# A change to a kernel

A Trainium2 kernel in Tile for eight cores. Each change is traced through the code before it is run; then its result is given, and at the end why.

## The inputs

From the reference program:

~~~python
kernel_name = 'mk_adj_resnorm_d1_adj_r2_60206b'
_drawn_inputs = setup_float32
def setup_float32(seed: int=0):
    np.random.seed(seed)
    _w = jnp.asarray
    def _rec_inputs():
        import jax
        import jax.numpy as jnp
        _gk = jax.random.key(0)
        x = 7.22e-05 + 1 * jax.random.normal(jax.random.fold_in(_gk, 1), (128, 128, 256), jnp.float32)
        _a = jax.random.bernoulli(jax.random.fold_in(_gk, 2), 0.125, (128, 128, 128))
        _a = jnp.logical_or(_a, jnp.swapaxes(_a, -1, -2))
        _a = jnp.logical_or(_a, jnp.eye(128, dtype=bool))
        _af = _a.astype(jnp.float32)
        _af = _af * jax.random.uniform(jax.random.fold_in(_gk, 3), (128, 128, 128), jnp.float32, 0.05, 1)
        adj = _af
        return (x, adj)
    x, adj = _rec_inputs()
    def _L0_gnn_setup():
        import jax, jax.numpy as jnp
        import numpy as np
        EPS_LN = 1e-05
        def hypergraph_conv(x, adj, W, b):
            N, C, _ = adj.shape
            H = (adj != 0).astype(x.dtype)
            w = adj.reshape(N, -1)[:, :C]
            xw = jnp.einsum('ncd,hd->nch', x, W)
            Dn = jnp.einsum('nce,ne->nc', H, w)
            Dn = jnp.where(Dn > 0, 1.0 / Dn, 0.0)
            Be = H.sum(axis=1)
            Be = jnp.where(Be > 0, 1.0 / Be, 0.0)
            m = Be[:, :, None] * jnp.einsum('nce,nch->neh', H, xw)
            out = Dn[:, :, None] * jnp.einsum('nce,neh->nch', H, m)
            return out + b
        def layer_norm(x, g, b):
            mu = jnp.mean(x, axis=-1, keepdims=True)
            var = jnp.var(x, axis=-1, keepdims=True)
            return (x - mu) * jax.lax.rsqrt(var + EPS_LN) * g + b
        key = jax.random.key(0)
        ks = jax.random.split(key, 4)
        N, C, Din, Dh, Dout = (16, 512, 256, 512, 256)
        x = jax.random.normal(ks[0], (N, C, Din), dtype=jnp.float32)
        adj = jax.random.uniform(ks[1], (N, C, C), dtype=jnp.float32, minval=0.1, maxval=1.0)
        W1 = jax.random.normal(ks[2], (Dh, Din), dtype=jnp.float32) * (1.0 / np.sqrt(Din))
        b1 = jnp.zeros((Dh,), dtype=jnp.float32)
        gamma = jnp.ones((Dh,), dtype=jnp.float32)
        beta = jnp.zeros((Dh,), dtype=jnp.float32)
        W2 = jax.random.normal(ks[3], (Dout, Dh), dtype=jnp.float32) * (1.0 / np.sqrt(Dh))
        b2 = jnp.zeros((Dout,), dtype=jnp.float32)
        return {'x': x, 'adj': adj, 'W1': W1, 'b1': b1, 'gamma': gamma, 'beta': beta, 'W2': W2, 'b2': b2}
    _L0_gnn_all = _L0_gnn_setup()
    _L0_gnn_in = {k: v for k, v in _L0_gnn_all.items() if k in ('W1', 'b1', 'gamma', 'beta', 'W2', 'b2')}
    del _L0_gnn_all
    return {'x': x, 'adj': adj, 'L0_gnn_W1': _L0_gnn_in['W1'], 'L0_gnn_b1': _L0_gnn_in['b1'], 'L0_gnn_gamma': _L0_gnn_in['gamma'], 'L0_gnn_beta': _L0_gnn_in['beta'], 'L0_gnn_W2': _L0_gnn_in['W2'], 'L0_gnn_b2': _L0_gnn_in['b2']}
def setup_float32(seed=0):
    import zlib
    import numpy as np
    out = dict(_drawn_inputs(seed))
    spreads = {'L0_gnn_b1': (0.0, 0.1),
     'L0_gnn_gamma': (1.0, 0.2),
     'L0_gnn_beta': (0.0, 0.1),
     'L0_gnn_b2': (0.0, 0.545)}
    factors = {}
    for name, (base, spread) in spreads.items():
        noise = np.random.default_rng([zlib.crc32(name.encode()), seed]).standard_normal(out[name].shape)
        drawn = base * np.exp(spread * noise) if base else spread * noise
        out[name] = jnp.asarray(drawn.astype(out[name].dtype))
    for name, factor in factors.items():
        out[name] = (out[name] * factor).astype(out[name].dtype)
    return out
def setup_inputs():
    return {k: jnp.asarray(v).astype(jnp.bfloat16) for k, v in setup_float32(0).items()}
~~~

## The kernel

This version passes the check below.

~~~python
from concourse import bass, mybir
from concourse.libnrt import ArmIdentity, get_dma_mask_from_physical
import contextlib
AF = mybir.ActivationFunctionType
ALU = mybir.AluOpType
BF = mybir.dt.bfloat16
F32 = mybir.dt.float32
ENG = mybir.EngineType
NCORE = 8
NG = 16
C = 128
D = 256
HID = 512
G = 2
NGR = NG // G
EPS = 1e-5
PIECES = [(0, 1), (2, 3), (4, 5), (6,), (7,)]
def input_shard_spec():
    axes = ("core_a", "core_b", "hbm")
    return {"x": (axes, None, None), "adj": (axes, None, None)}
class Op:
    def __init__(self, name, alts, deps, prio, opens=None, frees=None):
        self.name, self.alts, self.deps, self.prio = name, alts, deps, prio
        self.opens, self.frees = opens, frees
        self.start = self.end = self.eng = None
LAT = {"pe": 200, "act": 140, "dve": 130, "pool": 170, "load": 0}
TICK = 3413
class PeClock:
    def __init__(self):
        self.cols = {}
    def rate(self, t):
        k = int(t // TICK)
        if self.cols.get(k - 1, 0) < 3060:
            return 0.833
        return 0.513 if self.cols.get(k - 2, 0) >= 3060 else 0.417
    def run(self, t, shape):
        for n, cols in shape:
            for _ in range(n):
                t += max(cols * self.rate(t), 26)
                k = int(t // TICK)
                self.cols[k] = self.cols.get(k, 0) + cols
        return t
    def dur(self, t, shape):
        r = self.rate(t)
        return sum(n * max(cols * r, 26) for n, cols in shape)
def plan(ops, banks, slack, bias):
    free = {"pe": 0, "act": 0, "dve": 0, "pool": 0}
    slots = {k: [0] * n for k, n in banks.items()}
    held = {}
    clock = PeClock()
    users = {}
    need = {}
    ready = []
    def at(op):
        e0 = next(iter(op.alts))
        return max([d.end + (0 if e0 == "pe" and d.eng == "pe" else LAT[d.eng]) for d in op.deps] or [0])
    for op in ops:
        need[op] = sum(d.end is None for d in op.deps)
        for d in op.deps:
            if d.end is None:
                users.setdefault(d, []).append(op)
        if not need[op]:
            ready.append((op, at(op)))
    order = []
    while ready:
        cand = []
        for op, t0 in ready:
            t = t0
            if op.opens:
                q = slots[op.opens[0]]
                if not q:
                    continue
                t = max(t, min(q))
            best = None
            for e, (dur, _) in op.alts.items():
                s = max(t, free[e])
                f = s + (clock.dur(s, dur) if e == "pe" else dur) + bias.get((op.name, e), 0)
                if best is None or f < best[0]:
                    best = (f, s, e)
            cand.append((best[1], op.prio, best[2], op))
        first = min(c[0] for c in cand)
        t, _, e, op = min((c for c in cand if c[0] <= first + slack), key=lambda c: c[1])
        dur = op.alts[e][0]
        op.eng, op.start = e, t
        op.end = clock.run(t, dur) if e == "pe" else t + dur
        free[e] = op.end
        if op.opens:
            q = slots[op.opens[0]]
            q.remove(min(q))
            held[op.opens[1]] = op.opens[0]
        if op.frees:
            slots[held.pop(op.frees)].append(op.end + LAT[e])
        ready = [c for c in ready if c[0] is not op]
        order.append(op)
        for u in users.get(op, []):
            need[u] -= 1
            if not need[u]:
                ready.append((u, at(u)))
    order.sort(key=lambda o: o.start)
    return order
def kernel(tc, ins, outs):
    nc = tc.nc
    x, adj = ins["x"], ins["adj"]
    W1, b1 = ins["L0_gnn_W1"], ins["L0_gnn_b1"]
    gamma, beta = ins["L0_gnn_gamma"], ins["L0_gnn_beta"]
    W2, b2 = ins["L0_gnn_W2"], ins["L0_gnn_b2"]
    out = outs[0]
    is0 = nc.sync.partition_id() == 0
    with contextlib.ExitStack() as st:
        const = st.enter_context(tc.tile_pool(name="const", bufs=1))
        work = st.enter_context(tc.tile_pool(name="work", bufs=3))
        ps = st.enter_context(tc.tile_pool(name="ps", bufs=1, space=bass.MemoryType.PSUM))
        recv = [const.tile([128, NCORE, G * len(p), D], BF, name=f"recv{k}") for k, p in enumerate(PIECES)]
        osb = [const.tile([128, G * len(p), D], BF, name=f"osb{k}") for k, p in enumerate(PIECES)]
        cc = st.enter_context(tc.collective(
            replica_groups=[list(range(NCORE))],
            shared_outs=[r[:] for r in recv], sems=len(PIECES)))
        adj_sb = const.tile([128, NG, C], BF, name="adj_sb")
        x_sb = const.tile([128, NG, D], BF, name="x_sb")
        wrow = const.tile([NG, C], BF, name="wrow")
        prow = const.tile([12, 128], BF, name="prow")
        W1_sb = const.tile([128, 4, D], BF, name="W1_sb")
        W2_sb = const.tile([128, 2, HID], BF, name="W2_sb")
        b2bc = const.tile([128, D], BF, name="b2bc")
        b2h = const.tile([128, D], BF, name="b2h")
        gbc = const.tile([128, HID], BF, name="gbc")
        def load(a, b):
            nc.sync.dma_start(out=adj_sb[:, a:b, :], in_=adj[a:b].rearrange("n c e -> c n e"))
            nc.sync.dma_start(out=x_sb[:, a:b, :], in_=x[a:b].rearrange("n c e -> c n e"))
        nc.scalar.dma_start(out=wrow[:], in_=adj[:, 0, :])
        nc.scalar.dma_start(out=prow[0:4, :], in_=gamma[:].rearrange("(b p) -> b p", p=128))
        nc.scalar.dma_start(out=prow[4:8, :], in_=beta[:].rearrange("(b p) -> b p", p=128))
        nc.scalar.dma_start(out=prow[8:12, :], in_=b1[:].rearrange("(b p) -> b p", p=128))
        nc.scalar.dma_start(out=gbc[:], in_=gamma[:].unsqueeze(0).to_broadcast([128, HID]))
        nc.scalar.dma_start(out=b2bc[:], in_=b2[:].unsqueeze(0).to_broadcast([128, D]))
        load(0, 2)
        nc.sync.dma_start(out=W1_sb[:], in_=W1.rearrange("(b p) d -> p b d", p=128))
        load(2, 4)
        nc.sync.dma_start(out=W2_sb[:], in_=W2.rearrange("(b p) d -> p b d", p=128))
        load(4, 8)
        load(8, 16)
        ident = const.tile([128, 128], BF, name="ident")
        ident2 = const.tile([128, 128], BF, name="ident2")
        ones = const.tile([128, 128], BF, name="ones")
        twos = const.tile([128, 128], BF, name="twos")
        warmw = const.tile([128, 256], BF, name="warmw")
        epst = const.tile([128, 1], F32, name="epst")
        nc.vector.memset(epst[:], EPS)
        nc.vector.memset(ones[:], 1.0)
        nc.vector.memset(twos[:], 2.0)
        nc.gpsimd.memset(warmw[:], 0.0)
        warm = const.tile([128, 1], F32, name="warm")
        nc.scalar.activation(out=warm[:], in_=epst[:], func=AF.Sqrt)
        nc.gpsimd.affine_select(out=ident[:], in_=ones[:], compare_op=ALU.is_equal, fill=0.0,
                                base=0, pattern=[[-1, 128]], channel_multiplier=1)
        nc.gpsimd.affine_select(out=ident2[:], in_=twos[:], compare_op=ALU.is_equal, fill=0.0,
                                base=0, pattern=[[-1, 128]], channel_multiplier=1)
        BUFS = {"sa": 2, "pu": 2, "pz": 1, "py": 2, "pm": 1}
        pcol = const.tile([128, 12], F32, name="pcol")
        wcol = const.tile([128, NG], BF, name="wcol")
        gcol, becol, b1col = pcol[:, 0:4], pcol[:, 4:8], pcol[:, 8:12]
        W1T = const.tile([128, 2, HID], BF, name="W1T")
        W2T = const.tile([128, 4, D], BF, name="W2T")
        W2n = const.tile([128, 2, HID], BF, name="W2n")
        W2m = const.tile([128, 2, HID], BF, name="W2m")
        wmean = const.tile([128, 2], F32, name="wmean")
        junk = const.tile([128, HID], BF, name="junk")
        W2c = const.tile([128, 4, D], BF, name="W2c")
        brep = const.tile([128, 4, 128], BF, name="brep")
        tbc = const.tile([128, D], F32, name="tbc")
        T = {}
        ops = []
        def bank(tag, key):
            T[key] = ps.tile([128, 512], F32, name=tag, tag=tag, bufs=BUFS[tag])
            return T[key]
        def sb(name, g, shape, dt=BF, bufs=NGR):
            T[name, g] = work.tile(shape, dt, name=name, bufs=bufs)
            return T[name, g]
        def gc(t):
            return t.rearrange("p (a b) -> p a b", a=G)
        def add(name, alts, deps, prio, opens=None, frees=None):
            op = Op(name, alts, deps, prio + OFF.get(name, 0), opens, frees)
            ops.append(op)
            return op
        def mm(n, cols):
            return [(n, cols)]
        nop = (lambda: None)
        def load_at(t):
            op = Op("load", {"load": (0, nop)}, [], -1)
            op.eng, op.start, op.end = "load", t, t
            return op
        def params():
            key = ("pp", 0)
            def e1():
                pp = bank("pm", key)
                nc.tensor.matmul(pp[:, 16:32], lhsT=wrow[:], rhs=ident[0:NG, 0:NG], start=True, stop=True)
                nc.tensor.matmul(pp[:, 0:12], lhsT=prow[:], rhs=ident[0:12, 0:12], start=True, stop=True)
            def e2():
                nc.vector.tensor_copy(out=wcol[:], in_=T[key][:, 16:32])
                nc.vector.tensor_copy(out=pcol[:], in_=T[key][:, 0:12])
                nc.vector.tensor_scalar(out=b2h[:], in0=b2bc[:], scalar1=0.5, scalar2=None, op0=ALU.mult)
            a = add("pp", {"pe": (mm(2, 16), e1)}, [load_at(11500)], -5, opens=("pm", key))
            return add("pcol", {"dve": (300, e2)}, [a], -5, frees=key)
        def weights1():
            key = ("w1", 0)
            def e1():
                p = bank("pu", key)[:].bitcast(BF)
                for db in range(2):
                    for hb in range(4):
                        k = db * 4 + hb
                        nc.tensor.transpose(p[:, k * 128:(k + 1) * 128],
                                            W1_sb[:, hb, db * 128:(db + 1) * 128], ident[:])
            def e2():
                nc.vector.tensor_copy(out=W1T[:].rearrange("p a b -> p (a b)"), in_=T[key][:].bitcast(BF))
            a = add("w1t", {"pe": (mm(8, 128), e1)}, [load_at(W1_AT)], 5, opens=("pu", key))
            return add("W1T", {"dve": (600, e2), "act": (905, lambda: nc.scalar.copy(
                out=W1T[:].rearrange("p a b -> p (a b)"), in_=T[key][:].bitcast(BF)))}, [a], 5, frees=key)
        def weights2(pc):
            k0, k1, k2 = ("w2", 0), ("w2c", 0), ("w2b", 0)
            def eg(ob):
                nc.vector.tensor_tensor(out=W2n[:, ob, :], in0=W2_sb[:, ob, :], in1=gbc[:], op=ALU.mult)
            def em(ob):
                nc.scalar.activation(out=junk[:], in_=W2n[:, ob, :], func=AF.Copy, scale=1.0 / HID,
                                     accum_out=wmean[:, ob:ob + 1])
            def ec(ob):
                nc.vector.tensor_scalar(out=W2m[:, ob, :], in0=W2n[:, ob, :], scalar1=wmean[:, ob:ob + 1], scalar2=None,
                                        op0=ALU.subtract)
            def tr(src, key, tag):
                p = bank(tag, key)[:].bitcast(BF)
                for hb in range(4):
                    for ob in range(2):
                        k = hb * 2 + ob
                        nc.tensor.transpose(p[:, k * 128:(k + 1) * 128],
                                            src[:, ob, hb * 128:(hb + 1) * 128], ident[:])
            def flat(t):
                return t[:].rearrange("p a b -> p (a b)")
            def ebr():
                nc.gpsimd.tensor_tensor(out=brep[:], in0=ones[:].unsqueeze(1).to_broadcast([128, 4, 128]),
                                        in1=becol.unsqueeze(2).to_broadcast([128, 4, 128]), op=ALU.mult)
            def et():
                p = bank("py", k2)
                for hb in range(4):
                    nc.tensor.matmul(p[:, 0:256], lhsT=brep[:, hb, :], rhs=W2T[:, hb, :],
                                     start=hb == 0, stop=hb == 3)
            ld = load_at(W2_AT)
            g0 = add("w2n", {"dve": (333, lambda: eg(0))}, [ld], 6)
            m0 = add("w2mean", {"act": (620, lambda: em(0))}, [g0], 6)
            g1 = add("w2n", {"dve": (333, lambda: eg(1))}, [ld], 6)
            m1 = add("w2mean", {"act": (620, lambda: em(1))}, [g1], 6)
            c0 = add("w2m", {"dve": (260, lambda: ec(0))}, [m0], 6)
            c1 = add("w2m", {"dve": (260, lambda: ec(1))}, [m1], 6)
            tc_ = add("w2ct", {"pe": (mm(8, 128), lambda: tr(W2m, k1, "pz"))}, [c0, c1], 6, opens=("pz", k1))
            w2 = add("W2c", {"dve": (600, lambda: nc.vector.tensor_copy(out=flat(W2c), in_=T[k1][:].bitcast(BF))),
                             "act": (905, lambda: nc.scalar.copy(out=flat(W2c), in_=T[k1][:].bitcast(BF)))},
                     [tc_], 6, frees=k1)
            a = add("w2t", {"pe": (mm(8, 128), lambda: tr(W2_sb, k0, "py"))}, [ld], 7, opens=("py", k0))
            b = add("W2T", {"dve": (600, lambda: nc.vector.tensor_copy(out=flat(W2T), in_=T[k0][:].bitcast(BF))),
                            "act": (905, lambda: nc.scalar.copy(out=flat(W2T), in_=T[k0][:].bitcast(BF)))},
                    [a], 7, frees=k0)
            d = add("brep", {"pool": (1050, ebr)}, [pc], 6)
            e = add("t", {"pe": (mm(4, 256), et)}, [b, d], 7, opens=("py", k2))
            f = add("tbc", {"dve": (331, lambda: nc.vector.tensor_copy(out=tbc[:], in_=T[k2][:, 0:256])),
                            "act": (264, lambda: nc.scalar.copy(out=tbc[:], in_=T[k2][:, 0:256]))}, [e], 7, frees=k2)
            return f, w2
        def fillers(n):
            k = ("fill", 0)
            def ef(i):
                if i == 0:
                    bank("py", k)
                nc.tensor.matmul(T[k][:, 0:256], lhsT=warmw[:, 0:128], rhs=warmw[:], start=True, stop=True)
            prev = None
            for i in range(n):
                f = add("fill", {"pe": (mm(1, 256), lambda i=i: ef(i))}, [prev or load_at(FILL_AT)], 900,
                        opens=("py", k) if i == 0 else None, frees=k if i == n - 1 else None)
                prev = f
        def stage_a(g, pc):
            o = g * G
            s = slice(o, o + G)
            P = PA + g * 10
            k = ("sa", g)
            pk = ("px", g)
            def eH():
                nc.vector.tensor_scalar(out=sb("H", g, [128, G, C])[:], in0=adj_sb[:, s, :], scalar1=0.0, scalar2=None,
                                        op0=ALU.not_equal)
            def eT():
                sa, H = bank("sa", k), T["H", g]
                sah = sa[:, 0:128].bitcast(BF)
                for i in range(G):
                    nc.tensor.transpose(sah[:, i * 128:(i + 1) * 128], H[:, i, :], ident[:])
                for i in range(G):
                    nc.tensor.matmul(sa[:, 128 + i:129 + i], lhsT=H[:, i, :], rhs=ones[:, 0:1], start=True, stop=True)
            def eHT():
                nc.vector.tensor_copy(out=sb("HT", g, [128, G, C])[:], in_=gc(T[k][:, 0:128].bitcast(BF)))
            def eD():
                for i in range(G):
                    nc.tensor.matmul(T[k][:, 128 + G + i:129 + G + i], lhsT=T["HT", g][:, i, :],
                                     rhs=wcol[:, o + i:o + i + 1], start=True, stop=True)
            def eval_():
                nc.vector.tensor_copy(out=sb("val", g, [128, 2 * G], F32)[:], in_=T[k][:, 128:128 + 2 * G])
            def esafe():
                val = T["val", g]
                nc.vector.scalar_tensor_tensor(out=sb("safe", g, [128, 2 * G], F32)[:], in0=val[:], scalar=0.0,
                                               in1=val[:], op0=ALU.is_le, op1=ALU.max)
            def erec():
                nc.vector.reciprocal(out=sb("rec", g, [128, 2 * G], F32)[:], in_=T["safe", g][:])
            def ebd():
                nc.vector.scalar_tensor_tensor(out=sb("bd", g, [128, 2 * G], F32)[:], in0=T["val", g][:], scalar=0.0,
                                               in1=T["rec", g][:], op0=ALU.is_gt, op1=ALU.mult)
            def edg():
                nc.gpsimd.tensor_tensor(out=sb("dg", g, [128, G, C])[:],
                                        in0=ident[:].unsqueeze(1).to_broadcast([128, G, C]),
                                        in1=T["bd", g][:, G:2 * G].unsqueeze(2).to_broadcast([128, G, C]), op=ALU.mult)
            def edgv():
                dg = sb("dg", g, [128, G, C])
                for i in range(G):
                    nc.vector.tensor_scalar(out=dg[:, i, :], in0=ident[:], scalar1=T["bd", g][:, G + i:G + i + 1],
                                            scalar2=None, op0=ALU.mult)
            def epd():
                for i in range(G):
                    nc.tensor.matmul(T[k][:, 256 + i * 128:256 + (i + 1) * 128], lhsT=T["H", g][:, i, :],
                                     rhs=T["dg", g][:, i, :], start=True, stop=True)
            def eHD():
                nc.vector.tensor_tensor(out=sb("HD", g, [128, G, C])[:], in0=gc(T[k][:, 256:512]),
                                        in1=T["bd", g][:, 0:G].unsqueeze(2).to_broadcast([128, G, C]), op=ALU.mult)
            def eHDa():
                HD = sb("HD", g, [128, G, C])
                for i in range(G):
                    nc.scalar.activation(out=HD[:, i, :], in_=T[k][:, 256 + i * 128:256 + (i + 1) * 128], func=AF.Copy,
                                         scale=T["bd", g][:, i:i + 1])
            def epg():
                for i in range(G):
                    nc.tensor.matmul(T[k][:, i * 128:(i + 1) * 128], lhsT=T["HT", g][:, i, :],
                                     rhs=T["HD", g][:, i, :], start=True, stop=True)
            def eAT():
                nc.scalar.copy(out=sb("AT", g, [128, G, C])[:], in_=gc(T[k][:, 0:256]))
            def eATv():
                nc.vector.tensor_copy(out=sb("AT", g, [128, G, C])[:], in_=gc(T[k][:, 0:256]))
            def epx():
                px = bank("pu", pk)
                for db in range(2):
                    for i in range(G):
                        q = db * G + i
                        nc.tensor.matmul(px[:, q * 128:(q + 1) * 128], lhsT=x_sb[:, o + i, db * 128:(db + 1) * 128],
                                         rhs=T["AT", g][:, i, :], start=True, stop=True)
            def eAX():
                nc.scalar.copy(out=sb("AX", g, [128, 2, G * C])[:], in_=T[pk][:].rearrange("p (a b) -> p a b", a=2))
            def eAXv():
                nc.vector.tensor_copy(out=sb("AX", g, [128, 2, G * C])[:], in_=T[pk][:].rearrange("p (a b) -> p a b", a=2))
            H = add("H", {"dve": (135, eH)}, [load_at(ADJ_AT[g])], P)
            t = add("T", {"pe": (mm(G, 128) + mm(G, 1), eT)}, [H], P, opens=("sa", k))
            HT = add("HT", {"dve": (198, eHT)}, [t], P)
            Dm = add("D", {"pe": (mm(G, 1), eD)}, [HT, pc], P)
            v = add("val", {"dve": (70, eval_)}, [Dm], P)
            sf = add("safe", {"dve": (75, esafe)}, [v], P)
            rc = add("rec", {"dve": (95, erec)}, [sf], P)
            bd = add("bd", {"dve": (75, ebd)}, [rc], P)
            dg = add("dg", DGALT(edg, edgv), [bd], P)
            pd = add("pd", {"pe": (mm(G, 128), epd)}, [dg], P)
            HD = add("HD", {"dve": (335, eHD), "act": (500, eHDa)}, [pd], P)
            pg = add("pg", {"pe": (mm(G, 128), epg)}, [HD], P)
            AT = add("AT", {"act": (264, eAT), "dve": (332, eATv)}, [pg], P, frees=k)
            px = add("px", {"pe": (mm(2 * G, 128), epx)}, [AT, load_at(X_AT[g])], P, opens=("pu", pk))
            AX = add("AX", {"act": (478, eAX), "dve": (598, eAXv)}, [px], P, frees=pk)
            return AT, AX
        def stage_b(g, AX, w1):
            P = PB + g * 10
            Rs, Ss = [], []
            for h2 in range(2):
                k = ("pu", g, h2)
                def eu(k=k, h2=h2):
                    pu = bank("pu", k)
                    for j in range(2):
                        hb = h2 * 2 + j
                        for db in range(2):
                            nc.tensor.matmul(pu[:, j * 256:(j + 1) * 256], lhsT=W1T[:, db, hb * 128:(hb + 1) * 128],
                                             rhs=T["AX", g][:, db, :], start=db == 0, stop=db == 1)
                def eR(j, k=k, h2=h2):
                    hb = h2 * 2 + j
                    if hb == 0:
                        sb("R", g, [128, 4, G * C])
                        sb("S", g, [128, 4, G * C])
                    nc.scalar.activation(out=T["R", g][:, hb, :], in_=T[k][:, j * 256:(j + 1) * 256], func=AF.Relu,
                                         bias=b1col[:, hb:hb + 1])
                def eS(eng, h2=h2):
                    R, S = T["R", g], T["S", g]
                    q = slice(h2 * 2, h2 * 2 + 2)
                    eng.tensor_tensor(out=S[:, q, :], in0=R[:, q, :], in1=R[:, q, :], op=ALU.mult)
                u = add("u", {"pe": (mm(4, 256), eu)}, [AX, w1], P, opens=("pu", k))
                r0 = add("R", {"act": (358, lambda f=eR: f(0))}, [u] + Rs[:1], P)
                r1 = add("R", {"act": (358, lambda f=eR: f(1))}, [u, r0], P, frees=k)
                sq = add("S", SALT(lambda f=eS: f(nc.gpsimd), lambda f=eS: f(nc.vector)), [r0, r1], P)
                Rs += [r0, r1]
                Ss.append(sq)
            return Rs, Ss
        def stage_c(g, AT, Rs, Ss, tb, w2):
            o = g * G
            P = PC + g * 10
            piece = next(i for i, p in enumerate(PIECES) if g in p)
            ob = (g - PIECES[piece][0]) * G
            km, kz, ky = ("pm", g), ("pz", g), ("py", g)
            def epm():
                pm, R, S = bank("pm", km), T["R", g], T["S", g]
                for src, c0 in ((R, 0), (S, G)):
                    for i in range(G):
                        for hb in range(4):
                            nc.tensor.matmul(pm[:, c0 + i:c0 + i + 1], lhsT=src[:, hb, i * C:(i + 1) * C],
                                             rhs=ones[:, 0:1], start=hb == 0, stop=hb == 3)
            def em1():
                nc.vector.tensor_copy(out=sb("m1", g, [128, G], F32)[:], in_=T[km][:, 0:G])
            def emsq():
                nc.vector.tensor_tensor(out=sb("msq", g, [128, G], F32)[:], in0=T["m1", g][:], in1=T["m1", g][:],
                                        op=ALU.mult)
            def ee2():
                nc.vector.scalar_tensor_tensor(out=sb("e2", g, [128, G], F32)[:], in0=T[km][:, G:2 * G],
                                               scalar=float(HID), in1=T["msq", g][:], op0=ALU.mult, op1=ALU.max)
            def evar():
                nc.vector.tensor_tensor(out=sb("var", g, [128, G], F32)[:], in0=T["e2", g][:], in1=T["msq", g][:],
                                        op=ALU.subtract)
            def esd():
                nc.scalar.activation(out=sb("sd", g, [128, G], F32)[:], in_=T["var", g][:], func=AF.Sqrt,
                                     bias=epst[:], scale=1.0 / (HID * HID))
            def ers():
                nc.vector.reciprocal(out=sb("rs", g, [128, G], F32)[:], in_=T["sd", g][:])
            def ez(i):
                if i == 0:
                    bank("pz", kz)
                for hb in range(4):
                    nc.tensor.matmul(T[kz][:, i * 256:(i + 1) * 256], lhsT=T["R", g][:, hb, i * C:(i + 1) * C],
                                     rhs=W2c[:, hb, :], start=hb == 0, stop=hb == 3)
            def eZ(i):
                if i == 0:
                    sb("Z", g, [128, G, D])
                nc.vector.scalar_tensor_tensor(out=T["Z", g][:, i, :], in0=T[kz][:, i * 256:(i + 1) * 256],
                                               scalar=T["rs", g][:, i:i + 1], in1=tbc[:], op0=ALU.mult, op1=ALU.add)
            def exb(eng):
                eng.tensor_tensor(out=sb("xb", g, [128, G, D])[:], in0=x_sb[:, o:o + G, :],
                                  in1=b2h[:].unsqueeze(1).to_broadcast([128, G, D]), op=ALU.add)
            def epre():
                py = bank("py", ky)
                nc.tensor.matmul(py[:], lhsT=ident2[:], rhs=T["xb", g][:], start=True, stop=False)
            def ey(i):
                nc.tensor.matmul(T[ky][:, i * 256:(i + 1) * 256], lhsT=T["AT", g][:, i, :], rhs=T["Z", g][:, i, :],
                                 start=False, stop=i == G - 1)
            def ebn(i):
                if i == 0:
                    sb("st6", g, [128, G, 6], F32)
                    sb("mv", g, [128, G, 2], F32)
                nc.vector.bn_stats(out=T["st6", g][:, i, :], in_=T[ky][:, i * 256:(i + 1) * 256])
            def eba():
                for i in range(G):
                    nc.vector.bn_aggr(out=T["mv", g][:, i, :], in_=T["st6", g][:, i, :])
            def esd2():
                nc.scalar.activation(out=sb("sd2", g, [128, G], F32)[:], in_=T["mv", g][:, :, 1], func=AF.Sqrt,
                                     bias=epst[:])
            def ers2():
                nc.vector.reciprocal(out=sb("rs2", g, [128, G], F32)[:], in_=T["sd2", g][:])
            def enm():
                nc.vector.scalar_tensor_tensor(out=sb("nm", g, [128, G], F32)[:], in0=T["mv", g][:, :, 0], scalar=-1.0,
                                               in1=T["rs2", g][:], op0=ALU.mult, op1=ALU.mult)
            def eO(i):
                nc.scalar.activation(out=osb[piece][:, ob + i, :], in_=T[ky][:, i * 256:(i + 1) * 256],
                                     func=AF.Identity, bias=T["nm", g][:, i:i + 1], scale=T["rs2", g][:, i:i + 1])
            def eOv(i):
                nc.vector.tensor_scalar(out=osb[piece][:, ob + i, :], in0=T[ky][:, i * 256:(i + 1) * 256],
                                        scalar1=T["rs2", g][:, i:i + 1], scalar2=T["nm", g][:, i:i + 1],
                                        op0=ALU.mult, op1=ALU.add)
            pm = add("pm", {"pe": (mm(8 * G, 1), epm)}, Rs + Ss, P, opens=("pm", km))
            m1 = add("m1", {"dve": (70, em1)}, [pm], P)
            ms = add("msq", {"dve": (70, emsq)}, [m1], P)
            e2 = add("e2", {"dve": (70, ee2)}, [ms], P, frees=km)
            va = add("var", {"dve": (70, evar)}, [e2], P)
            sd = add("sd", {"act": (190, esd)}, [va], P)
            rs = add("rs", {"dve": (80, ers)}, [sd], P)
            z0 = add("z", {"pe": (mm(4, 256), lambda: ez(0))}, Rs + [w2], P, opens=("pz", kz))
            z1 = add("z", {"pe": (mm(4, 256), lambda: ez(1))}, [z0], P)
            Z0 = add("Z", {"dve": (396, lambda: eZ(0))}, [z1, rs, tb], P)
            Z1 = add("Z", {"dve": (396, lambda: eZ(1))}, [z1, rs, tb, Z0], P, frees=kz)
            xb = add("xb", {"dve": (340, lambda: exb(nc.vector)), "pool": (1107, lambda: exb(nc.gpsimd))},
                     [load_at(X_AT[g]), pc], P)
            pr = add("pre", {"pe": (mm(1, 512), epre)}, [z1, xb], P, opens=("py", ky))
            y0 = add("y", {"pe": (mm(1, 256), lambda: ey(0))}, [pr, Z0, AT], P)
            y1 = add("y", {"pe": (mm(1, 256), lambda: ey(1))}, [y0, Z1], P)
            b0 = add("bn", {"dve": (335, lambda: ebn(0))}, [y1], P)
            b1 = add("bn", {"dve": (335, lambda: ebn(1))}, [y1, b0], P)
            ba = add("ba", {"dve": (230, eba)}, [b0, b1], P)
            s2 = add("sd2", {"act": (190, esd2)}, [ba], P)
            r2 = add("rs2", {"dve": (80, ers2)}, [s2], P)
            nm = add("nm", {"dve": (75, enm)}, [r2], P)
            oo = {"act": (451, lambda: eO(0)), "dve": (460, lambda: eOv(0))}
            o2 = {"act": (451, lambda: eO(1)), "dve": (460, lambda: eOv(1))}
            if g < NGR - 1:
                del oo["dve"], o2["dve"]
            O0 = add("O", oo, [nm], P)
            O1 = add("O", o2, [nm, O0] if g < NGR - 1 else [nm], P, frees=ky)
            if g == PIECES[piece][-1]:
                add("send", {"pool": (2000, lambda: send(piece))}, [O0, O1], PS + g * 10)
        outr = out.rearrange("(r n) c d -> c r n d", r=NCORE)
        def send(k):
            o, n, O = PIECES[k][0] * G, G * len(PIECES[k]), osb[k]
            for arm in tc.SwitchCoreId([ENG.Pool], n=256):
                rank = int(arm.logical) % 8
                if rank == 0:
                    cc.wait_entry_barrier(synchronizes=[recv[k][:]])
                    cc.wait_inc(cc.sems[k], sum(nmask(arm, r) for r in range(1, 8)), acquire=[recv[k][:]])
                else:
                    dst = target(arm)
                    cc.remote_dma(recv[k][:, rank], O[:], remote_sem=cc.sems[k], pid=dst.pa.pnc,
                                  routing_id=arm.pa.rid,
                                  dma_engine_mask=get_dma_mask_from_physical(arm.pa.phys, dst.pa.phys))
            nc.sync.dma_start(out=outr[:, 0, o:o + n, :], in_=O[:], cond=is0)
            for r in range(1, NCORE):
                nc.sync.dma_start(out=outr[:, r, o:o + n, :], in_=recv[k][:, r], cond=is0)
        PA, PB, PC, PS = 20, 10, 0, 0
        OFF = {}
        BIAS = {("S", "pool"): -600}
        SLACK = 60
        NFILL, FILL_AT = 12, 10260
        W1_AT, W2_AT = 13200, 15300
        ADJ_AT = [11400, 13300, 16000, 16000, 17500, 17500, 17500, 17500]
        X_AT = [12400, 14200, 16700, 16700, 18500, 18500, 18500, 18500]
        def SALT(p, v):
            return {"pool": (1107, p), "dve": (340, v)}
        def DGALT(p, v):
            return {"pool": (569, p), "dve": (326, v)}
        pc = params()
        fillers(NFILL)
        w1 = weights1()
        tb, w2 = weights2(pc)
        for g in range(NGR):
            AT, AX = stage_a(g, pc)
            Rs, Ss = stage_b(g, AX, w1)
            stage_c(g, AT, Rs, Ss, tb, w2)
        order = plan(ops, BUFS, SLACK, BIAS)
        with tc.manual_schedule(engines={ENG.PE, ENG.Activation, ENG.DVE, ENG.Pool}):
            for op in order:
                op.alts[op.eng][1]()
_PHYS = {}
def _arm_of(node, logical):
    if not _PHYS:
        for k in range(256):
            a = ArmIdentity(k, n=256)
            _PHYS[(k // 128, int(a.logical) % 128)] = a
    return _PHYS[(node, logical % 128)]
def target(arm, r=0):
    lg = int(arm.logical)
    return _arm_of(int(arm) // 128, lg - lg % 8 + r)
def nmask(arm, r):
    src, dst = target(arm, r), target(arm, 0)
    return bin(get_dma_mask_from_physical(src.pa.phys, dst.pa.phys)).count("1")
~~~

## The check

Each version is built for the chip and then run in the instruction-level simulator with its race detector on. The run must end, and the outputs must be finite and agree with the reference within bounds. A version can fail by a data race, a semaphore race, a deadlock, NaN or inf, wrong values, a read of memory that it has not written, or a refusal by the build. The simulator fills memory that was never written with NaN and refuses most reads of bytes that still belong to an earlier tile. Tile gives a tile its slot at its first write; tiles of one tag take their slots in the order in which the code first writes them, while other ready work may be reordered; a deadlock over slots is found when the kernel is built. The race detector takes semaphore waits and drains, with what follows from them, as order. Queue order serves between TensorE's matmuls and transposes, except in the row-tile case below; on another engine it does not order a compute instruction's write after an earlier compute instruction's read, whatever the distance. It also counts as data races, when nothing orders them, two engines on one PSUM bank and 32-partition quadrant, reads included; two matmuls from different row tiles of one tiling mode into one bank and quadrant; and two Pool instructions in which different Q7 cores both read or both write the same 16 partitions, the cores being counted from each operand's start partition. A wait on an engine's compute instruction covers its earlier compute instructions. Most reads of SBUF or PSUM bytes last written under another tensor's name are refused, padding included.

## Change 1, to the kernel above

~~~diff
--- before.py
+++ after.py
@@ -14,7 +14,7 @@
 G = 2
 NGR = NG // G
 EPS = 1e-5
-PIECES = [(0, 1), (2, 3), (4, 5), (6,), (7,)]
+PIECES = [(g,) for g in range(NGR)]
 def input_shard_spec():
     axes = ("core_a", "core_b", "hbm")
     return {"x": (axes, None, None), "adj": (axes, None, None)}
@@ -23,6 +23,7 @@
         self.name, self.alts, self.deps, self.prio = name, alts, deps, prio
         self.opens, self.frees = opens, frees
         self.start = self.end = self.eng = None
+        self.pre = 0
 LAT = {"pe": 200, "act": 140, "dve": 130, "pool": 170, "load": 0}
 TICK = 3413
 class PeClock:
@@ -73,7 +74,7 @@
                 t = max(t, min(q))
             best = None
             for e, (dur, _) in op.alts.items():
-                s = max(t, free[e])
+                s = max(t, free[e] + op.pre)
                 f = s + (clock.dur(s, dur) if e == "pe" else dur) + bias.get((op.name, e), 0)
                 if best is None or f < best[0]:
                     best = (f, s, e)
@@ -124,33 +125,36 @@
         b2bc = const.tile([128, D], BF, name="b2bc")
         b2h = const.tile([128, D], BF, name="b2h")
         gbc = const.tile([128, HID], BF, name="gbc")
-        def load(a, b):
-            nc.sync.dma_start(out=adj_sb[:, a:b, :], in_=adj[a:b].rearrange("n c e -> c n e"))
-            nc.sync.dma_start(out=x_sb[:, a:b, :], in_=x[a:b].rearrange("n c e -> c n e"))
-        nc.scalar.dma_start(out=wrow[:], in_=adj[:, 0, :])
-        nc.scalar.dma_start(out=prow[0:4, :], in_=gamma[:].rearrange("(b p) -> b p", p=128))
-        nc.scalar.dma_start(out=prow[4:8, :], in_=beta[:].rearrange("(b p) -> b p", p=128))
-        nc.scalar.dma_start(out=prow[8:12, :], in_=b1[:].rearrange("(b p) -> b p", p=128))
-        nc.scalar.dma_start(out=gbc[:], in_=gamma[:].unsqueeze(0).to_broadcast([128, HID]))
-        nc.scalar.dma_start(out=b2bc[:], in_=b2[:].unsqueeze(0).to_broadcast([128, D]))
-        load(0, 2)
-        nc.sync.dma_start(out=W1_sb[:], in_=W1.rearrange("(b p) d -> p b d", p=128))
-        load(2, 4)
-        nc.sync.dma_start(out=W2_sb[:], in_=W2.rearrange("(b p) d -> p b d", p=128))
-        load(4, 8)
-        load(8, 16)
+        load_a = lambda a, b: nc.sync.dma_start(out=adj_sb[:, a:b, :], in_=adj[a:b].rearrange("n c e -> c n e"))
+        load_x = lambda a, b: nc.sync.dma_start(out=x_sb[:, a:b, :], in_=x[a:b].rearrange("n c e -> c n e"))
+        epst = const.tile([128, 1], F32, name="epst")
+        nc.vector.memset(epst[:], EPS)
+        warm = const.tile([128, 1], F32, name="warm")
+        with tc.manual_schedule(engines={ENG.Activation, ENG.SP}):
+            nc.scalar.activation(out=warm[:], in_=epst[:], func=AF.Sqrt)
+            nc.scalar.dma_start(out=prow[8:12, :], in_=b1[:].rearrange("(b p) -> b p", p=128))
+            nc.scalar.dma_start(out=prow[4:8, :], in_=beta[:].rearrange("(b p) -> b p", p=128))
+            nc.scalar.dma_start(out=gbc[:], in_=gamma[:].unsqueeze(0).to_broadcast([128, HID]))
+            nc.scalar.dma_start(out=b2bc[:], in_=b2[:].unsqueeze(0).to_broadcast([128, D]))
+            load_a(0, 2)
+            nc.sync.dma_start(out=wrow[:], in_=adj[:, 0, :])
+            load_x(0, 2)
+            nc.sync.dma_start(out=W1_sb[:], in_=W1.rearrange("(b p) d -> p b d", p=128))
+            load_a(2, 4)
+            nc.sync.dma_start(out=W2_sb[:], in_=W2.rearrange("(b p) d -> p b d", p=128))
+            load_x(2, 4)
+            load_a(4, 8)
+            load_x(4, 8)
+            load_a(8, 16)
+            load_x(8, 16)
         ident = const.tile([128, 128], BF, name="ident")
         ident2 = const.tile([128, 128], BF, name="ident2")
         ones = const.tile([128, 128], BF, name="ones")
         twos = const.tile([128, 128], BF, name="twos")
         warmw = const.tile([128, 256], BF, name="warmw")
-        epst = const.tile([128, 1], F32, name="epst")
-        nc.vector.memset(epst[:], EPS)
         nc.vector.memset(ones[:], 1.0)
         nc.vector.memset(twos[:], 2.0)
-        nc.gpsimd.memset(warmw[:], 0.0)
-        warm = const.tile([128, 1], F32, name="warm")
-        nc.scalar.activation(out=warm[:], in_=epst[:], func=AF.Sqrt)
+        nc.vector.memset(warmw[:], 0.0)
         nc.gpsimd.affine_select(out=ident[:], in_=ones[:], compare_op=ALU.is_equal, fill=0.0,
                                 base=0, pattern=[[-1, 128]], channel_multiplier=1)
         nc.gpsimd.affine_select(out=ident2[:], in_=twos[:], compare_op=ALU.is_equal, fill=0.0,
@@ -158,7 +162,7 @@
         BUFS = {"sa": 2, "pu": 2, "pz": 1, "py": 2, "pm": 1}
         pcol = const.tile([128, 12], F32, name="pcol")
         wcol = const.tile([128, NG], BF, name="wcol")
-        gcol, becol, b1col = pcol[:, 0:4], pcol[:, 4:8], pcol[:, 8:12]
+        becol, b1col = pcol[:, 4:8], pcol[:, 8:12]
         W1T = const.tile([128, 2, HID], BF, name="W1T")
         W2T = const.tile([128, 4, D], BF, name="W2T")
         W2n = const.tile([128, 2, HID], BF, name="W2n")
@@ -190,17 +194,21 @@
             op.eng, op.start, op.end = "load", t, t
             return op
         def params():
-            key = ("pp", 0)
+            kw, kp = ("pw", 0), ("pp", 0)
             def e1():
-                pp = bank("pm", key)
-                nc.tensor.matmul(pp[:, 16:32], lhsT=wrow[:], rhs=ident[0:NG, 0:NG], start=True, stop=True)
-                nc.tensor.matmul(pp[:, 0:12], lhsT=prow[:], rhs=ident[0:12, 0:12], start=True, stop=True)
+                nc.tensor.matmul(bank("pm", kw)[:, 0:16], lhsT=wrow[:], rhs=ident[0:NG, 0:NG], start=True, stop=True)
             def e2():
-                nc.vector.tensor_copy(out=wcol[:], in_=T[key][:, 16:32])
-                nc.vector.tensor_copy(out=pcol[:], in_=T[key][:, 0:12])
-                nc.vector.tensor_scalar(out=b2h[:], in0=b2bc[:], scalar1=0.5, scalar2=None, op0=ALU.mult)
-            a = add("pp", {"pe": (mm(2, 16), e1)}, [load_at(11500)], -5, opens=("pm", key))
-            return add("pcol", {"dve": (300, e2)}, [a], -5, frees=key)
+                nc.tensor.matmul(bank("pm", kp)[:, 0:12], lhsT=prow[:], rhs=ident[0:12, 0:12], start=True, stop=True)
+            w = add("pw", {"pe": (mm(1, 16), e1)}, [load_at(W_AT)], -5, opens=("pm", kw))
+            wc = add("wcol", {"dve": (80, lambda: nc.vector.tensor_copy(out=wcol[:], in_=T[kw][:, 0:16]))}, [w], -5,
+                     frees=kw)
+            p = add("pp", {"pe": (mm(1, 16), e2)}, [load_at(P_AT)], -5, opens=("pm", kp))
+            pc = add("pcol", {"dve": (80, lambda: nc.vector.tensor_copy(out=pcol[:], in_=T[kp][:, 0:12]))}, [p], -5,
+                     frees=kp)
+            bh = add("b2h", {"dve": (135, lambda: nc.vector.tensor_scalar(out=b2h[:], in0=b2bc[:], scalar1=0.5,
+                                                                          scalar2=None, op0=ALU.mult))},
+                     [load_at(B2_AT)], 5)
+            return wc, pc, bh
         def weights1():
             key = ("w1", 0)
             def e1():
@@ -243,9 +251,10 @@
                     nc.tensor.matmul(p[:, 0:256], lhsT=brep[:, hb, :], rhs=W2T[:, hb, :],
                                      start=hb == 0, stop=hb == 3)
             ld = load_at(W2_AT)
-            g0 = add("w2n", {"dve": (333, lambda: eg(0))}, [ld], 6)
+            lg = load_at(G_AT)
+            g0 = add("w2n", {"dve": (333, lambda: eg(0))}, [ld, lg], 6)
             m0 = add("w2mean", {"act": (620, lambda: em(0))}, [g0], 6)
-            g1 = add("w2n", {"dve": (333, lambda: eg(1))}, [ld], 6)
+            g1 = add("w2n", {"dve": (333, lambda: eg(1))}, [ld, lg], 6)
             m1 = add("w2mean", {"act": (620, lambda: em(1))}, [g1], 6)
             c0 = add("w2m", {"dve": (260, lambda: ec(0))}, [m0], 6)
             c1 = add("w2m", {"dve": (260, lambda: ec(1))}, [m1], 6)
@@ -362,7 +371,7 @@
             px = add("px", {"pe": (mm(2 * G, 128), epx)}, [AT, load_at(X_AT[g])], P, opens=("pu", pk))
             AX = add("AX", {"act": (478, eAX), "dve": (598, eAXv)}, [px], P, frees=pk)
             return AT, AX
-        def stage_b(g, AX, w1):
+        def stage_b(g, AX, w1, pc):
             P = PB + g * 10
             Rs, Ss = [], []
             for h2 in range(2):
@@ -386,7 +395,7 @@
                     q = slice(h2 * 2, h2 * 2 + 2)
                     eng.tensor_tensor(out=S[:, q, :], in0=R[:, q, :], in1=R[:, q, :], op=ALU.mult)
                 u = add("u", {"pe": (mm(4, 256), eu)}, [AX, w1], P, opens=("pu", k))
-                r0 = add("R", {"act": (358, lambda f=eR: f(0))}, [u] + Rs[:1], P)
+                r0 = add("R", {"act": (358, lambda f=eR: f(0))}, [u, pc] + Rs[:1], P)
                 r1 = add("R", {"act": (358, lambda f=eR: f(1))}, [u, r0], P, frees=k)
                 sq = add("S", SALT(lambda f=eS: f(nc.gpsimd), lambda f=eS: f(nc.vector)), [r0, r1], P)
                 Rs += [r0, r1]
@@ -476,7 +485,7 @@
             Z0 = add("Z", {"dve": (396, lambda: eZ(0))}, [z1, rs, tb], P)
             Z1 = add("Z", {"dve": (396, lambda: eZ(1))}, [z1, rs, tb, Z0], P, frees=kz)
             xb = add("xb", {"dve": (340, lambda: exb(nc.vector)), "pool": (1107, lambda: exb(nc.gpsimd))},
-                     [load_at(X_AT[g]), pc], P)
+                     [load_at(X_AT[g]), bh], P)
             pr = add("pre", {"pe": (mm(1, 512), epre)}, [z1, xb], P, opens=("py", ky))
             y0 = add("y", {"pe": (mm(1, 256), lambda: ey(0))}, [pr, Z0, AT], P)
             y1 = add("y", {"pe": (mm(1, 256), lambda: ey(1))}, [y0, Z1], P)
@@ -493,7 +502,7 @@
             O0 = add("O", oo, [nm], P)
             O1 = add("O", o2, [nm, O0] if g < NGR - 1 else [nm], P, frees=ky)
             if g == PIECES[piece][-1]:
-                add("send", {"pool": (2000, lambda: send(piece))}, [O0, O1], PS + g * 10)
+                add("send", {"pool": (450, lambda: send(piece))}, [O0, O1], PS + g * 10).pre = 1500
         outr = out.rearrange("(r n) c d -> c r n d", r=NCORE)
         def send(k):
             o, n, O = PIECES[k][0] * G, G * len(PIECES[k]), osb[k]
@@ -508,27 +517,27 @@
                                   routing_id=arm.pa.rid,
                                   dma_engine_mask=get_dma_mask_from_physical(arm.pa.phys, dst.pa.phys))
             nc.sync.dma_start(out=outr[:, 0, o:o + n, :], in_=O[:], cond=is0)
-            for r in range(1, NCORE):
-                nc.sync.dma_start(out=outr[:, r, o:o + n, :], in_=recv[k][:, r], cond=is0)
+            for j in range(n):
+                nc.sync.dma_start(out=outr[:, 1:NCORE, o + j, :], in_=recv[k][:, 1:NCORE, j], cond=is0)
         PA, PB, PC, PS = 20, 10, 0, 0
         OFF = {}
         BIAS = {("S", "pool"): -600}
         SLACK = 60
         NFILL, FILL_AT = 12, 10260
-        W1_AT, W2_AT = 13200, 15300
+        W1_AT, W2_AT, W_AT, P_AT, G_AT, B2_AT = 13200, 15300, 11600, 12800, 14500, 15000
         ADJ_AT = [11400, 13300, 16000, 16000, 17500, 17500, 17500, 17500]
         X_AT = [12400, 14200, 16700, 16700, 18500, 18500, 18500, 18500]
         def SALT(p, v):
             return {"pool": (1107, p), "dve": (340, v)}
         def DGALT(p, v):
             return {"pool": (569, p), "dve": (326, v)}
-        pc = params()
+        wc, pc, bh = params()
         fillers(NFILL)
         w1 = weights1()
         tb, w2 = weights2(pc)
         for g in range(NGR):
-            AT, AX = stage_a(g, pc)
-            Rs, Ss = stage_b(g, AX, w1)
+            AT, AX = stage_a(g, wc)
+            Rs, Ss = stage_b(g, AX, w1, pc)
             stage_c(g, AT, Rs, Ss, tb, w2)
         order = plan(ops, BUFS, SLACK, BIAS)
         with tc.manual_schedule(engines={ENG.PE, ENG.Activation, ENG.DVE, ENG.Pool}):
~~~

### Trace

1. The hunks in order.
- `PIECES` becomes eight one-group pieces. This touches the `recv{k}` and `osb{k}` tiles, `sems=len(PIECES)` and the sends.
- `Op` gains `self.pre = 0`, and `plan` uses `free[e] + op.pre`.
- The loads are rewritten: `load` splits into `load_a` and `load_x`; `epst` and `warm` move up; the DMAs go inside a `manual_schedule` block over Activation and SP; `wrow` moves to the SP queue; the `prow[0:4]` load from `gamma` is gone.
- The `warmw` memset moves from GpSimd to VectorE.
- `gcol` is dropped.
- `params` splits into `pw`/`wcol`, `pp`/`pcol` and `b2h`. Both matmuls use tag `pm`.
- The `w2n` ops gain a planning dependency on `G_AT`.
- `stage_b` gains `pc`; `xb` depends on `bh`; `stage_a` receives `wc`.
- The send costs 450 with `pre` 1500.
- The final stores of `recv` go per graph `j` with seven ranks each.

2. Pieces and space. Before, the pieces summed to 2+2+2+1+1 = 8 groups; now they are 8 times 1. Each `recv{k}` is 8·2·256·2 = 8192 bytes per partition, and eight make 65,536. Before, it was 3·16,384 + 2·8,192 = 65,536. `osb` is 8·1024 = 8192 bytes, as before. Space does not grow beyond padding.
In `stage_c`, for g=0 `piece`=0 and `ob`=0; for g=4 `piece`=4 and `ob`=(4-4)·2=0; for g=7 `piece`=7 and `ob`=0. `osb[piece][:, ob + i, :]` writes indices 0 and 1 of a tile with two. The condition `g == PIECES[piece][-1]` holds for every g, so there are eight sends.

3. Do the sends index within eight semaphores? `cc.sems[k]` with k from 0 to 7 meets `sems=len(PIECES)` = 8, and `shared_outs` follows the same list. Each piece has its own semaphore, and the wait sums `nmask(arm, r)` over r=1..7, one remote DMA per rank. The code of that wait is unchanged, and no increment of another piece meets it.

4. The stores. For k=3, o=6 and n=2. `outr[:, 0, 6:8, :]` comes from `O[:]`. Then j=0 and j=1 write `outr[:, 1:NCORE, 6 + j, :]` from `recv[k][:, 1:NCORE, j]`. Both sides are [128, 7, 256]. Rank 0 and ranks 1 to 7 together cover every row, with no overlap. The partition dimension stays dim 0 of the SBUF side, as the Trainium skill's SBUF page requires. Shapes agree.

5. `op.pre` in `plan` only raises the modelled start of a send. `add` returns the `Op`, so `.pre = 1500` sets an attribute. Emission is still sorted by start, and a dependant starts no earlier than its dependency ends. Nothing here touches memory.

6. The `pm` tag has one buffer. Is its order of use sound? `pw` opens it at about 11600 or later, `wcol` frees it 80 after its own start, and `pp` opens it from 12800, freed by `pcol`. `stage_c`'s `pm` needs `Rs`, whose `r0` now depends on `pc`, so it follows `pcol`. The plan keeps each open after the preceding free, and the cycle question closes at `frees=kw` and `frees=kp`.

7. Names. `bh` in `stage_c` is a closure variable assigned by `wc, pc, bh = params()` before the loop runs. `P_AT`, `W_AT`, `G_AT` and `B2_AT` are set before `params()` is called. `gcol` has no other use in the printed code. `epst` is memset before `warm` reads it. `warmw` is written by VectorE, which may write SBUF bf16.

8. `wrow` on SP: `nc.sync.dma_start(out=wrow[:], in_=adj[:, 0, :])` fills all 16 rows of [16, 128]. The matmul `lhsT=wrow[:], rhs=ident[0:NG, 0:NG]` contracts 16 partitions, all written. Output columns 0:16 are exactly what `wcol` copies. That one holds.

9. `prow`: who writes each of its twelve rows? The tile is `const.tile([12, 128], BF, name="prow")`. Before the change three DMAs wrote rows 0:4, 4:8 and 8:12. Now the printed writers are `prow[8:12, :]` from `b1` and `prow[4:8, :]` from `beta`. No memset of `prow` exists, and `gbc` takes its gamma into a different tile. Rows 0:4 therefore have no writer.
Does a reader still touch them? Dropping `gcol` removes only the consumer of the result. The matmul is still `nc.tensor.matmul(bank("pm", kp)[:, 0:12], lhsT=prow[:], rhs=ident[0:12, 0:12], ...)`, and `prow[:]` is all twelve partitions. Rows 0:4 are read although never written.

10. Would the zeros of the identity hide those rows? The Trainium skill's TensorE page gives a matmul as `lhsT.T @ rhs`, so out[m, n] is the sum over k=0..11 of prow[k, m]·ident[k, n]. For n=4, the first beta column, the terms k=0..3 are unwritten values times 0. The simulator fills such memory with NaN, and NaN times 0 is NaN. So columns 4 to 11 are spoilt as well as 0 to 3, at every m.
`pcol` then carries NaN into `becol` and `b1col`. `brep` and `tbc` take the first; the `Relu` bias in `eR` takes the second. No schedule avoids it, since no DMA writes rows 0:4 at any time.

11. Remaining places, briefly. `b2h` reads `b2bc`, which is loaded whole, and Tile tracks that dependency, whatever `B2_AT` guesses. The `w2n` ops read `gbc`, fully loaded. `wcol` and `pcol` are separate tiles, each copied whole. The two transposed results use the same tag one after the other, each with `start=True`, over the columns later read. No second fault appears.

12. Weighing. The one fault is certain: the `pp` matmul takes `prow[:]` with four partitions that nothing in the kernel writes, and it comes early, before any output is formed. It is met first as a read of never-written memory; the NaN in `pcol` and the outputs is its consequence, so E is the nearest alternative name. The forecast is a failure by reading memory that was never written.

Verdict before the run: it reads memory that it has not written, or goes out of bounds (chance of passing: 3 in 100).

### Result

The version read memory that it had not written, or went out of bounds.

~~~text
concourse.bass_interp.WorkerFailure: Worker process crashed during simulation: 1 (exit code 1), 2 (exit code 1), 3 (exit code 1), 5 (exit code 1), 6 (exit code 1), 7 (exit code 1), 8 (exit code 1)
Worker 1 raised RuntimeError: Attempt to read data for sbuf tensor prow_127 (id: 25) accessed memory that's partially uninitialized
(The other workers' errors are in this exception's `raised`, and on stderr.)
~~~

## Trying a fix

Step 9 found this fault: `prow_127` (id 25) is the tile named `prow`, "partially uninitialized" because its rows 0:4 have no writer. Packing `beta` and `b1` into eight rows from partition 0 keeps the gamma load dropped. Only worker 1's error is printed.

~~~diff
--- before.py
+++ after.py
@@ -120,5 +120,5 @@
         x_sb = const.tile([128, NG, D], BF, name="x_sb")
         wrow = const.tile([NG, C], BF, name="wrow")
-        prow = const.tile([12, 128], BF, name="prow")
+        prow = const.tile([8, 128], BF, name="prow")
         W1_sb = const.tile([128, 4, D], BF, name="W1_sb")
         W2_sb = const.tile([128, 2, HID], BF, name="W2_sb")
@@ -133,6 +133,6 @@
         with tc.manual_schedule(engines={ENG.Activation, ENG.SP}):
             nc.scalar.activation(out=warm[:], in_=epst[:], func=AF.Sqrt)
-            nc.scalar.dma_start(out=prow[8:12, :], in_=b1[:].rearrange("(b p) -> b p", p=128))
-            nc.scalar.dma_start(out=prow[4:8, :], in_=beta[:].rearrange("(b p) -> b p", p=128))
+            nc.scalar.dma_start(out=prow[4:8, :], in_=b1[:].rearrange("(b p) -> b p", p=128))
+            nc.scalar.dma_start(out=prow[0:4, :], in_=beta[:].rearrange("(b p) -> b p", p=128))
             nc.scalar.dma_start(out=gbc[:], in_=gamma[:].unsqueeze(0).to_broadcast([128, HID]))
             nc.scalar.dma_start(out=b2bc[:], in_=b2[:].unsqueeze(0).to_broadcast([128, D]))
@@ -161,7 +161,7 @@
                                 base=0, pattern=[[-1, 128]], channel_multiplier=1)
         BUFS = {"sa": 2, "pu": 2, "pz": 1, "py": 2, "pm": 1}
-        pcol = const.tile([128, 12], F32, name="pcol")
+        pcol = const.tile([128, 8], F32, name="pcol")
         wcol = const.tile([128, NG], BF, name="wcol")
-        becol, b1col = pcol[:, 4:8], pcol[:, 8:12]
+        becol, b1col = pcol[:, 0:4], pcol[:, 4:8]
         W1T = const.tile([128, 2, HID], BF, name="W1T")
         W2T = const.tile([128, 4, D], BF, name="W2T")
@@ -199,10 +199,10 @@
                 nc.tensor.matmul(bank("pm", kw)[:, 0:16], lhsT=wrow[:], rhs=ident[0:NG, 0:NG], start=True, stop=True)
             def e2():
-                nc.tensor.matmul(bank("pm", kp)[:, 0:12], lhsT=prow[:], rhs=ident[0:12, 0:12], start=True, stop=True)
+                nc.tensor.matmul(bank("pm", kp)[:, 0:8], lhsT=prow[:], rhs=ident[0:8, 0:8], start=True, stop=True)
             w = add("pw", {"pe": (mm(1, 16), e1)}, [load_at(W_AT)], -5, opens=("pm", kw))
             wc = add("wcol", {"dve": (80, lambda: nc.vector.tensor_copy(out=wcol[:], in_=T[kw][:, 0:16]))}, [w], -5,
                      frees=kw)
             p = add("pp", {"pe": (mm(1, 16), e2)}, [load_at(P_AT)], -5, opens=("pm", kp))
-            pc = add("pcol", {"dve": (80, lambda: nc.vector.tensor_copy(out=pcol[:], in_=T[kp][:, 0:12]))}, [p], -5,
+            pc = add("pcol", {"dve": (80, lambda: nc.vector.tensor_copy(out=pcol[:], in_=T[kp][:, 0:8]))}, [p], -5,
                      frees=kp)
             bh = add("b2h", {"dve": (135, lambda: nc.vector.tensor_scalar(out=b2h[:], in0=b2bc[:], scalar1=0.5,
~~~

The two DMAs now write all eight rows that the `pp` matmul reads, and its eight output columns are exactly those copied to `pcol`. `becol` takes columns 0:4 and `b1col` columns 4:8, matching the rows of `beta` and `b1`. The new risk is a mismatched slice, but all printed uses go through those two names. A fault in the eight sends or the regrouped stores could have been hidden, though none shows in the code. A pass is likely. Chance of passing: 90 in 100.

The patched version passed the check.

The pass confirms that the eight-row packing ends the unwritten read and that the eight sends and regrouped stores show no fault in the check. The patched version was not run on a chip. The patch cures the fault, adds no wait and gives up no part of the change. Restoring the `prow[0:4, :]` load with the old columns is another place to mend, at the price of the dropped DMA. No run tested the other hunks alone.

## Why change 1 failed

The deciding rule is the checker's, stated with the check and seen in the message: a plain matmul's read of SBUF that was never written is refused. The matmul's operand is the whole of `prow[:]`, so all its partitions count as read, whatever the identity holds. In the kernel before the change the gamma DMA filled those rows.

A chip is not settled (not run). By `lhsT.T @ rhs`, finite leftovers in rows 0 to 3 meet identity zeros in columns 4 to 11, and nothing reads columns 0 to 3 of `pcol`. A NaN or infinity left there would spoil `becol` and `b1col`.

The trace in hindsight. Step 9 decided it by counting writers of the twelve rows against `lhsT=prow[:]`, and step 12 ranked the read ahead of the NaN, as the message confirms. Step 6 is false in a number: "`wcol` frees it 80 after its own start"; `plan` appends `op.end + LAT[e]`, so 80 + 130 = 210. The ordering it supports still holds. Step 9's "removes only the consumer of the result" is false too: `gcol` was assigned and never read. The NaN path of steps 10 and 12 into `pcol` and the outputs was not run, because the read was refused first. The patched version retains the eight pieces, `pre`, the new stores and the split `params`, which settles the doubts of steps 2 to 8 for the check.

To carry over. When a change removes a load into part of a packed tile because nothing uses its values, check every read of that tile that covers the part: a matmul over `prow[:]` reads all its partitions, and identity zeros do not make unwritten rows unread.
